# A change to a kernel

A Trainium2 kernel in raw Bass. Each change is traced through the code before it is run; then its result is given, and at the end why.

## The inputs

From the reference program:

~~~python
kernel_name = 'mk_adj_preln_d4_adj_r2_9f3f6d'
~~~

The reference program's inputs, by name, type and shape:

~~~text
x: float32 [8, 1024, 64]
adj: float32 [1024, 1024]
L0_gnn_H: float32 [1024, 64]
L0_gnn_W: float32 [64, 64]
L0_gnn_W_ind: float32 [64, 64]
L0_gnn_a_node: float32 [64]
L0_gnn_a_gn: float32 [64]
L0_gnn_a_ge: float32 [64]
L0_gnn_fcW: float32 [64, 128]
L0_gnn_fcb: float32 [128]
L0_gnn_av: float32 [128]
L1_gnn_W: float32 [64, 64]
L1_gnn_a: float32 [128]
L2_gnn_net_params: float32 [8192]
L3_gnn_Wh: float32 [8, 64, 128]
L3_gnn_bh: float32 [8, 128]
L3_gnn_W_out: float32 [1024, 64]
L3_gnn_b_out: float32 [64]
~~~

## The kernel

This version passes the check below. Parts that the changes do not touch are left out, as marked.

~~~python
from contextlib import ExitStack, contextmanager
import concourse.bass as bass
from concourse import mybir
ALU = mybir.AluOpType
ACT = mybir.ActivationFunctionType
F32 = mybir.dt.float32
F32R = mybir.dt.float32r
BF16 = mybir.dt.bfloat16
AX = mybir.AxisListType.X
P = 128
B, N, F = 8, 1024, 64
NT = N // P
HALF = N // 2
QUARTER = N // 4
HEADS, HID = 8, 128
# ... lines 16 to 20 left out
    def __init__(self, eng, sem, base=0):
        self.eng, self.sem, self.base, self.n = eng, sem, base, 0
# ... lines 23 to 28 left out
    before = nc.snapshot_sems()
# ... lines 30 to 34 left out
def layer_norm(nc, m, name, g):
    with ExitStack() as ctx:
# ... lines 37 to 50 left out
        loaded = nc.alloc_semaphore(name + "_loaded")
# ... lines 52 to 57 left out
        def _(sp):
            sp.wait_ge(cleared, len(g.clear))
            for place, src in g.loads:
                sp.dma_start(place, src).then_inc(loaded, 16)
            sp.wait_ge(loaded, 16 * len(g.loads))
        @block.vector
        def _(dve):
            link = Chain(dve, step)
            for q in range(parts):
                r = slice(q * rp, (q + 1) * rp)
                link(dve.tensor_reduce(mean[:, r], x[:, r, :], AX, ALU.add))
                link(dve.tensor_scalar(mean[:, r], mean[:, r], 1.0 / F, None, ALU.mult))
                dve.tensor_tensor(h[:, r, :], x[:, r, :],
                                  mean[:, r].unsqueeze(2).to_broadcast([P, rp, F]),
                                  ALU.subtract).then_inc(centred, 1)
            for q in range(parts):
                r = slice(q * rp, (q + 1) * rp)
                dve.wait_ge(squared, q + 1)
                ins = dve.tensor_reduce(var[:, r], sq[:, r, :], AX, ALU.add)
                link(ins)
            dve.tensor_scalar(var[:], var[:], 1.0 / F, EPS, ALU.mult, ALU.add).then_inc(var_ready, 1)
# ... lines 79 to 81 left out
            dve.scalar_tensor_tensor(out=h, in0=h, scalar=0.0,
                                     in1=var[:].unsqueeze(2).to_broadcast([P, rows, F]),
                                     op0=ALU.max, op1=ALU.mult)
        @block.scalar
        def _(act):
            for q in range(parts):
                r = slice(q * rp, (q + 1) * rp)
# ... lines 89 to 92 left out
def attention_pipeline(nc, m, ctx, name, vector_tiles):
    a = Mem()
    a.vector_tiles = vector_tiles
    def sb(n, shape, dt=F32):
        return ctx.enter_context(nc.sbuf_tensor(f"{name}_{n}", shape, dt))
    def sem(n):
        return nc.alloc_semaphore(f"{name}_{n}")
# ... lines 100 to 104 left out
    a.row_inv = sb("row_inv", [P, 2, NT])
    a.inv_cols = sb("inv_cols", [P, HALF])
    a.z = sb("z", [P, 2, HALF])
# ... lines 108 to 113 left out
    a.inv_ready = sem("inv_ready")
    a.inv_turned = sem("inv_turned")
    a.inv_copied = sem("inv_copied")
    a.z_ready = sem("z_ready")
    a.z_normed = sem("z_normed")
    return a
def pe_turn(pe, m, a, g, t, first):
    pe.wait_ge(a.exp_ready, g * NT + t + 1)
    for half in range(2):
        if not (first and t == 0):
            pe.wait_ge(a.copied[half], g * NT + t)
        for k in range(4):
            j = half * 4 + k
            ins = pe.transpose(m.ps_turn[:, half, k * P:(k + 1) * P],
                               a.weights[:, t % 3, j * P:(j + 1) * P], m.ident[:])
        ins.then_inc(a.turned[half], 1)
def pe_inverse_rows(pe, m, a, g, par):
    pe.wait_ge(a.inv_ready, g + 1)
    for t in range(NT):
        side, col = t // 2 % 2, t // 4 * QUARTER + t % 2 * P
        ins = pe.matmul(m.ps_misc[side * F:(side + 1) * F, 1, col:col + P],
                        a.row_inv[:, par, t:t + 1].to_broadcast([P, F]), m.ident[:],
                        start=True, stop=True)
    ins.then_inc(a.inv_turned, 1)
def pe_values(pe, m, a, g, half, js, values):
# ... lines 139 to 141 left out
    for j in js:
        for side in range(2):
            i = half * HALF + side * QUARTER
# ... lines 145 to 147 left out
    if half == 1 and js[-1] == NT - 1:
        ins.then_inc(a.z_ready, 1)
# ... lines 150 to 153 left out
def dve_mask(dve, m, a, g, par, t, scores, mask, first, alone=False):
# ... lines 155 to 159 left out
    dve.tensor_tensor_reduce(a.masked[:, t % 2, :], scores, mask, -1.0, HUGE, ALU.add, ALU.min,
# ... lines 161 to 167 left out
def dve_inverse(dve, m, a, g, par):
    dve.wait_ge(a.exp_ready, g * NT + NT)
    dve.reciprocal(a.row_inv[:, par, :], a.row_sum[:, par, :]).then_inc(a.inv_ready, 1)
def dve_normalise(dve, m, a, g, par):
    dve.wait_ge(a.z_ready, g + 1)
    dve.wait_ge(a.inv_copied, g + 1)
    dve.tensor_tensor(a.z[:, par, :], m.ps_misc[:, 0, :], a.inv_cols[:], ALU.mult)\
       .then_inc(a.z_normed, 1)
def act_exp(act, m, a, g, par, t, first):
# ... lines 177 to 179 left out
    act.activation(a.weights[:, t % 3, :], a.masked[:, t % 2, :], ACT.Exp, scale=-1.0,
# ... lines 181 to 193 left out
def split(nc, ctx, name, shape):
    return (ctx.enter_context(nc.sbuf_tensor(name + "_hi", shape, F32R)),
            ctx.enter_context(nc.sbuf_tensor(name + "_lo", shape, F32R)))
def empty_rows(nc, m):
    with ExitStack() as ctx:
# ... lines 199 to 212 left out
        def _(dve):
# ... lines 214 to 220 left out
            dve.tensor_scalar(sign[:], top[:], 0.0, -1.0, ALU.is_gt, ALU.mult).then_inc(found, 1)
            dve.wait_ge(found, 2)
            dve.wait_ge(counted, 1)
            dve.scalar_tensor_tensor(out=m.row_scale[:], in0=m.ps_score[:, 0, 0:NT * B]
                                     .rearrange("p (t b) -> p t b", b=B), scalar=0.0,
                                     in1=sign[:], op0=ALU.is_gt, op1=ALU.mult)
            dve.wait_ge(turned, 1)
            dve.tensor_scalar(m.marks[:], m.ps_score[:, 1, :], ZERO_COL, None, ALU.mult)
        @block.tensor
        def _(pe):
# ... lines 231 to 237 left out
            for t in range(NT):
                ins = pe.matmul(m.ps_score[:, 1, t * P:(t + 1) * P], zero[:, t, :], m.ident[:],
                                start=True, stop=True)
            ins.then_inc(turned, 1)
def last_attention(nc, m, w, d, x_saved):
    name = "hid"
    HEAD_UNITS = B * HEADS
    UNITS = HEAD_UNITS + B
    TILES = UNITS * NT
    Q = 32
    NB = N // Q
    RING = 4
    with ExitStack() as ctx:
        def sb(n, shape, dt=F32):
            return ctx.enter_context(nc.sbuf_tensor(f"{name}_{n}", shape, dt))
        def sem(n):
            return nc.alloc_semaphore(f"{name}_{n}")
# ... lines 255 to 263 left out
        row_inv = sb("row_inv", [P, 2, NT])
        inv_cols = sb("inv_cols", [P, P, NT])
        z = sb("z", [P, N])
        hidden = sb("hidden", [P, N])
        share = sb("share", [P, HALF])
        inv_rows = nc.dram_tensor("hid_inv_rows", (2, P, NT), F32).ap()
        row_space = nc.dram_tensor("hid_row_space", (2 * B, N, F), F32).ap()
        mark_rows = nc.dram_tensor("hid_mark_rows", (B, N), F32).ap()
        masks = sb("masks", [P, 2, N], BF16)
        x_in = wz[:].rearrange("p h d -> p (h d)").rearrange("p (k t f) -> p k t f", k=2, f=F)
        col_mask = sb("col_mask", [P, 2, N], BF16)
        col_flag = sb("col_flag", [P, B, NT], BF16)
# ... lines 276 to 283 stand in the diff
        gram_split = sem("gram_split")
        x_copied = sem("x_copied")
        rows_loaded = sem("rows_loaded")
        out_rows_loaded = sem("out_rows_loaded")
        weights_loaded = sem("weights_loaded")
        rows_saved = sem("rows_saved")
# ... lines 290 to 305 left out
        z_ready = sem("z_ready")
        z_normed = sem("z_normed")
        inv_ready = sem("inv_ready")
# ... lines 309 to 311 left out
        hidden_read = sem("hidden_read")
        hidden_done = sem("hidden_done")
        out_ready = sem("out_ready")
        out_taken = sem("out_taken")
        out_added = sem("out_added")
        rows_turned = sem("rows_turned")
        rows_back = sem("rows_back")
        flag_step = sem("flag_step")
        flags_ready = sem("flags_ready")
# ... lines 321 to 329 stand in the diff
        stored = sem("stored")
        def wide(lo):
            return m.ps_low[:, lo:lo + 2, :].rearrange("p a n -> p (a n)")
        def y_banks(g):
            return 0 if g == 0 else 2
        def prep_bank(n, k):
            return k if n == 0 else 1
        def batch_of(g):
            return g // HEADS if g < HEAD_UNITS else g - HEAD_UNITS
        def turn_back(p):
            if p % HEADS == 2 and HEADS < p < HEAD_UNITS + HEADS:
                return p // HEADS - 1
            return None
# ... lines 343 to 360 stand in the diff
                             allow_slow_non_contiguous=True).then_inc(col_stored, 16)
            def spread_flags(b):
# ... lines 363 to 368 stand in the diff
            def load_x(b):
                if b >= 2:
# ... lines 371 to 376 stand in the diff
            def store(b):
                sp.wait_ge(final_ready, b + 1)
                sp.dma_start(d["out"][:, :, b, :], x_in[:, b % 2, :, :]).then_inc(stored, 16)
            def load_marks(b):
                sp.dma_start(m.marks[:], mark_rows[b].rearrange("(a n) -> a n", a=1).to_broadcast([P, N]))\
                  .then_inc(marks_loaded, 16)
            sp.dma_start(mark_rows, m.marks[0:B, :]).then_inc(marks_stored, 16)
            for place, src in w.loads:
                sp.dma_start(place, src).then_inc(weights_loaded, 16)
# ... lines 386 to 395 stand in the diff
                    if g:
                        sp.wait_ge(z_normed, g)
                    sp.dma_start(inv_cols[:].rearrange("p i t -> p (i t)"),
                                 inv_rows[g % 2].rearrange("(a p) t -> a (p t)", a=1).to_broadcast([P, N]))\
                        .then_inc(inv_spread, 16)
                if g % HEADS == HEADS - 3 and g // HEADS + 1 < B:
                    sp.wait_ge(y_split, g + 3)
                    load_marks(g // HEADS + 1)
# ... lines 404 to 420 stand in the diff
                if HEAD_UNITS <= g < UNITS:
                    load_x(g - HEAD_UNITS)
                if HEAD_UNITS - 3 <= g < UNITS - 3:
                    spread_flags(g - HEAD_UNITS + 3)
            sp.wait_ge(stored, 16 * B)
        @block.tensor
        def _(pe):
            def turn_rows(n, part, bank):
                for k in range(4):
                    t = 4 * part + k
                    for c in range(2):
                        ins = pe.matmul(m.ps_low[c * F:(c + 1) * F, bank, k * P:(k + 1) * P],
                                        m.h[:, t, n, :], m.ident[:], start=True, stop=True)
                return ins
            def rows_of_out(b):
                pe.wait_ge(out_added, (HEADS - 1) * (b + 1))
                for t in range(NT):
                    c, k = t // 2, t % 2
                    ins = pe.matmul(m.ps_low[k * F:(k + 1) * F, 1, c * P:(c + 1) * P], m.h[:, t, b, :],
                                    m.ident[:], start=True, stop=True)
                ins.then_inc(rows_turned, 1)
            def project(g):
                if g >= HEAD_UNITS:
                    pe.wait_ge(rows_back, g - HEAD_UNITS + 1)
# ... lines 445 to 448 left out
                for half in range(2):
                    for k in range(2):
                        ins = pe.matmul(m.ps_low[:, y_banks(g) + half, :], gram[k][:, g % HEADS, :],
                                        xs[:, g // HEADS % 2, half * HALF:(half + 1) * HALF],
                                        start=(k == 0), stop=(k == 1))
                ins.then_inc(y_ready, 1)
            def score(i):
# ... lines 456 to 462 left out
                for half in range(2):
                    for k in range(2):
                        ins = pe.matmul(m.ps_score[:, i % 2, half * HALF:(half + 1) * HALF],
                                        xs[:, batch_of(g) % 2, t * P:(t + 1) * P],
                                        y[g % 2][k][:, half * HALF:(half + 1) * HALF],
                                        start=(k == 0), stop=(k == 1))
                ins.then_inc(scores_ready, 1)
            def values(g, part):
                if part == 0:
                    if g >= HEAD_UNITS:
                        pe.wait_ge(out_rows_loaded, 16 * P // Q * (g - HEAD_UNITS + 1))
                    elif g % HEADS == 0:
                        pe.wait_ge(rows_loaded, 16 * P // Q * (g // HEADS + 1))
                    pe.wait_ge(tile_turned, (g + 1) * NT)
                    if g:
                        pe.wait_ge(hidden_read, g)
                    if g + 2 < UNITS:
                        pe.wait_ge(y_copied, g + 3)
                for b in range(part * NB // 4, (part + 1) * NB // 4):
                    c = b % 2
                    for a in range(P // Q):
                        ins = pe.matmul(m.ps_low[c * F:(c + 1) * F, a, 0:NT * Q],
                                        x_rep[a * Q:(a + 1) * Q, batch_of(g) % 2, b, :],
                                        weights_t[a * Q:(a + 1) * Q, g % 2, b, :, :],
# ... lines 487 to 489 left out
            def head_out(g):
                pe.wait_ge(z_normed, g + 1)
                if g:
                    pe.wait_ge(out_taken, g)
                for half in range(2):
                    ins = pe.matmul(m.ps_low[:, half, :], wz[:, g % HEADS, :],
# ... lines 496 to 509 stand in the diff
                pe.wait_ge(z_ready, g + 2)
                for half in range(2):
                    ins = pe.matmul(m.ps_low[half * F:(half + 1) * F, 0, :], wo[:, g % HEADS, :],
                                    hidden[:, half * HALF:(half + 1) * HALF],
                                    start=True, stop=True)
                ins.then_inc(out_ready, 1)
# ... lines 516 to 519 left out
            for h in range(HEADS):
# ... lines 521 to 523 left out
                pe.matmul(m.ps_low[:, h % 2, 0:P], w2, w2, start=True, stop=True).then_inc(gram_ready, 1)
# ... lines 525 to 529 left out
            for g in range(UNITS + 2):
                n, u = g // HEADS + 1, g % HEADS
                for t in range(NT):
                    if g * NT + t + 2 < TILES:
                        score(g * NT + t + 2)
                    if t == 0:
                        if n < B and u in (4, 5):
                            pe.wait_ge(x_split, 2 * n + u - 3)
                        if g and turn_back(g - 1) is not None:
                            pe.wait_ge(rows_back, turn_back(g - 1) + 1)
# ... lines 540 to 543 left out
                    if 2 <= t < 6 and 1 <= g <= UNITS:
                        values(g - 1, t - 2)
                    if t == 6 and n < B and u in (3, 4):
                        pe.wait_ge(z_ready, g)
                        turn_rows(n, u - 3, prep_bank(n, u - 3)).then_inc(x_turned, 1)
                    if t == 6 and turn_back(g) is not None:
                        pe.wait_ge(z_ready, g)
                        rows_of_out(turn_back(g))
                    if t == 6 and 2 <= g < HEAD_UNITS + 2:
                        project_out(g - 2)
                    if t == 7 and g + 2 < UNITS:
                        if g:
                            pe.wait_ge(z_ready, g)
# ... lines 557 to 560 left out
        def _(dve):
            def split_rows(n, part):
                dve.wait_ge(x_hi_ready, 2 * n + part + 1)
                cols = slice(part * HALF, (part + 1) * HALF)
                dve.tensor_tensor(xs[F:P, n % 2, cols], m.ps_low[F:P, prep_bank(n, part), :],
                                  xs[F:P, n % 2, cols], ALU.subtract).then_inc(x_split, 1)
            def find_largest(b):
                dve.wait_ge(rows_back, b + 1)
                dve.tensor_reduce(largest[:, b, :], m.h[:, :, b, :], AX, ALU.max, apply_absolute_value=True)\
                   .then_inc(flag_step, 1)
            def build_mask(i):
                b, t = i // NT - HEAD_UNITS, i % NT
                if t == 0:
                    dve.wait_ge(col_spread, 16 * (b + 1))
# ... lines 575 to 578 left out
            def mask_tile(i):
# ... lines 580 to 583 left out
                if g < HEAD_UNITS:
                    mask, scale = m.mask[:, t, :], m.row_scale[:, t, g // HEADS:g // HEADS + 1]
                else:
                    b = g - HEAD_UNITS
                    dve.wait_ge(mask_built, b * NT + t + 1)
                    mask, scale = masks[:, t % 2, :], row_flag[:, b, t:t + 1]
                dve.tensor_tensor_reduce(ring[:, i % RING, :], m.ps_score[:, i % 2, :], mask, scale, HUGE,
                                         ALU.add, ALU.min,
                                         neg_max[:, g % 2, t:t + 1]).then_inc(masked_ready, 1)
            def turn_tile(i):
                g, t = i // NT, i % NT
                dve.wait_ge(exp_ready, i + 1)
                if t == 0 and g >= 2:
                    dve.wait_ge(values_ready, g - 1)
                dve.transpose(weights_t[:, g % 2, :, t, :],
                              ring[:, i % RING, :].rearrange("p (b j) -> p b j", j=Q)).then_inc(tile_turned, 1)
            def leaky(g):
                dve.wait_ge(hidden_read, g + 1)
# ... lines 602 to 610 stand in the diff
                dve.wait_ge(gram_hi, h + 1)
                dve.tensor_tensor(gram[1][:, h, :], m.ps_low[:, h % 2, 0:P], gram[0][:, h, :],
                                  ALU.subtract).then_inc(gram_split, 1)
            dve.wait_ge(x_copied, 16)
            mask_tile(0)
            mask_tile(1)
            for g in range(UNITS + 2):
                n, u = g // HEADS + 1, g % HEADS
                for t in range(NT):
# ... lines 620 to 626 left out
                    if t == 1 and 1 <= g <= UNITS:
# ... lines 628 to 630 left out
                    if t == 1 and g and turn_back(g - 1) is not None:
                        find_largest(turn_back(g - 1))
# ... lines 633 to 635 left out
        def _(act):
            def round_rows(n, part):
                act.wait_ge(x_turned, 2 * n + part + 1)
                act.copy(xs[:, n % 2, part * HALF:(part + 1) * HALF],
                         m.ps_low[:, prep_bank(n, part), :]).then_inc(x_hi_ready, 1)
            def round_y(g):
# ... lines 642 to 645 left out
                if g >= HEAD_UNITS:
                    act.copy(xs[0:F, g % 2, :], m.ps_low[0:F, 2:4, :].rearrange("p a n -> p (a n)"))
# ... lines 648 to 654 left out
            def exp_tile(i):
                g, t = i // NT, i % NT
                act.wait_ge(masked_ready, i + 1)
                act.activation(ring[:, i % RING, :], ring[:, i % RING, :], ACT.Exp, scale=-1.0,
                               bias=neg_max[:, g % 2, t:t + 1],
                               accum_out=row_sum[:, g % 2, t:t + 1]).then_inc(exp_ready, 1)
            def copy_z(g):
# ... lines 662 to 664 left out
                act.copy(z[:].rearrange("p (t a j) -> p a t j", t=NT, a=P // Q),
                         m.ps_low[:, :, 0:NT * Q].rearrange("p a (t j) -> p a t j", j=Q)).then_inc(z_ready, 1)
            def activate(g):
                act.wait_ge(hidden_ready, g + 1)
                if g:
                    act.wait_ge(out_ready, g)
                act.activation(hidden[:], wide(0), ACT.Identity, bias=bias[:, g % HEADS:g % HEADS + 1])\
                   .then_inc(hidden_read, 1)
            def final_activate(g):
                b = g - HEAD_UNITS
                act.wait_ge(hidden_ready, g + 1)
                act.wait_ge(out_ready, HEAD_UNITS)
# ... lines 677 to 684 stand in the diff
                if adds > 0:
                    act.wait_ge(out_added, adds)
                if g % HEADS == 0:
                    act.copy(m.h[:, :, g // HEADS, :], m.ps_low[:, 0, :].rearrange("p (t f) -> p t f", f=F))\
                        .then_inc(out_taken, 1)
                else:
                    act.copy(share[:], m.ps_low[:, 0, :]).then_inc(out_taken, 1)
            def take_rows(b):
                act.wait_ge(rows_turned, b + 1)
                act.copy(m.h[:, :, b, :].rearrange("p (h c) f -> p h c f", h=2),
                         m.ps_low[:, 1, :].rearrange("p (c h f) -> p h c f", h=2, f=F)).then_inc(rows_back, 1)
            round_rows(0, 0)
            round_rows(0, 1)
            for h in range(HEADS):
                act.wait_ge(gram_ready, h + 1)
                act.copy(gram[0][:, h, :], m.ps_low[:, h % 2, 0:P]).then_inc(gram_hi, 1)
# ... lines 701 to 703 left out
            for g in range(UNITS + 2):
                n, u = g // HEADS + 1, g % HEADS
                for t in range(NT):
                    if g < UNITS:
                        exp_tile(g * NT + t)
                    if t == 0 and g + 1 < UNITS:
# ... lines 710 to 714 left out
                    if t == 3 and HEAD_UNITS <= g + 1 < UNITS:
                        copy_lo(g + 1)
                    if t == 6 and 1 <= g <= UNITS:
# ... lines 718 to 720 left out
                    if t == 6 and turn_back(g) is not None:
                        take_rows(turn_back(g))
                    if t == 6 and n < B and u in (3, 4):
                        round_rows(n, u - 3)
                    if t == 7 and g + 2 < UNITS:
                        round_y(g + 2)
        @block.gpsimd
        def _(pool):
            def split_y(g):
                pool.wait_ge(y_copied, g + 1)
                pool.wait_ge(y_hi, g + 1)
                if g >= HEAD_UNITS:
                    pool.tensor_tensor(y[g % 2][1][:], y_wide[:], y[g % 2][0][:], ALU.subtract)\
# ... lines 734 to 737 left out
                pool.tensor_tensor(y_wide[:], y_wide[:], y[g % 2][0][:], ALU.subtract).then_inc(y_lo, 1)
                pool.wait_ge(y_lo, g + 1)
                pool.tensor_tensor(y[g % 2][1][:], y_wide[:], m.marks[:], ALU.add).then_inc(y_split, 1)
            def normalise(g):
                pool.wait_ge(z_ready, g + 1)
                pool.wait_ge(inv_spread, 16 * (g + 1))
                rows = z[:].rearrange("p (t i) -> p t i", t=NT)
                pool.tensor_tensor(rows, rows, inv_cols[:].rearrange("p i t -> p t i"), ALU.mult)\
                    .then_inc(z_normed, 1)
            def add_out(g):
                if g % HEADS == 0:
                    return
                adds = g - g // HEADS - 1
                pool.wait_ge(out_taken, g + 1)
                if adds > 0:
                    pool.wait_ge(out_added, adds)
# ... lines 754 to 768 stand in the diff
                    .then_inc(flags_ready, 1)
                pool.tensor_scalar(row_flag[:, b, :], largest[:, b, :], 0.0, -1.0, ALU.is_gt, ALU.mult)\
                    .then_inc(flags_ready, 1)
            def add_x(g):
                b = g - HEAD_UNITS
                link = Chain(pool, final_step, b)
                pool.wait_ge(hidden_read, g + 1)
                pool.wait_ge(x_in_loaded, 16 * (b + 1))
# ... lines 777 to 794 stand in the diff
def project(nc, m, ctx, name, weight, width, dests):
    turned = ctx.enter_context(nc.sbuf_tensor(name + "_turned", [P, B // 2, N], F32))
    ready = nc.alloc_semaphore(name + "_ready")
    copied = nc.alloc_semaphore(name + "_copied")
    done = nc.alloc_semaphore(name + "_done")
    taken = [nc.alloc_semaphore(f"{name}_taken{i}") for i in range(2)]
    with ExitStack() as inner:
# ... lines 802 to 804 left out
        def _(pe):
            for q in range(B // 2):
                if q >= 2:
                    pe.wait_ge(copied, q - 1)
                for t in range(NT):
                    ins = pe.transpose(m.ps_score[:, q % 2, t * P:(t + 1) * P],
                                       m.h[:, t, 2 * q:2 * q + 2, :].rearrange("p a f -> p (a f)"),
                                       m.ident[:])
# ... lines 813 to 842 left out
def mix(nc, m, ctx, name, values, finish, act_finish=None):
# ... lines 844 to 848 left out
    with ExitStack() as inner:
# ... lines 850 to 869 left out
        def _(dve):
            for t in range(NT):
                dve.wait_ge(rounded, t + 1)
                dve.tensor_tensor(lo[:, t, :], values(t), hi[:, t, :], ALU.subtract).then_inc(parted, 1)
# ... lines 874 to 876 left out
class Weights:
    def __init__(self, nc, ctx, name):
        self.nc, self.ctx, self.name, self.clear, self.loads = nc, ctx, name, [], []
    def buffer(self, n, shape):
        return self.ctx.enter_context(self.nc.sbuf_tensor(f"{self.name}_{n}", shape, F32))
# ... lines 882 to 935 left out
def graph_layer(nc, m, g):
    with ExitStack() as ctx:
        for r in range(2):
            with ExitStack() as part:
# ... lines 940 to 942 left out
                def finish(dve, t, ps):
# ... lines 944 to 947 left out
                    return dve.scalar_tensor_tensor(out=x, in0=ps, scalar=0.0, in1=x,
                                                    op0=ALU.max, op1=ALU.add)
                mix(nc, m, part, f"gl{r}_m", lambda t: zw[:, t, :, :].rearrange("p b f -> p (b f)"), finish)
def graph_attention_layer(nc, m, g):
    name = "gat"
    with ExitStack() as ctx:
        def sb(n, shape, dt=F32):
            return ctx.enter_context(nc.sbuf_tensor(f"{name}_{n}", shape, dt))
        def sem(n):
            return nc.alloc_semaphore(f"{name}_{n}")
# ... lines 958 to 961 left out
        with ExitStack() as prep:
# ... lines 963 to 966 left out
            def _(pe):
                rows = w_rows[:].rearrange("o a f -> o (a f)")
                pe.matmul(m.ps_misc[:, 0, 0:P], rows, a_cols[:, 1:2].to_broadcast([F, P]),
# ... lines 970 to 973 left out
            def _(dve):
# ... lines 975 to 977 left out
                for k in range(2):
                    half = slice(k * F, (k + 1) * F)
# ... lines 980 to 987 left out
        z_exp = sb("z_exp", [P, HALF])
# ... lines 989 to 998 left out
        def _(pe):
            def spread_e2(u):
                for half in range(2):
                    ins = pe.matmul(m.ps_score[:, u % 2, half * HALF:(half + 1) * HALF],
                                    a2_w[:, u % 2, :], x_t[:, u // 2, half * HALF:(half + 1) * HALF],
# ... lines 1004 to 1014 left out
            for u in range(B):
# ... lines 1016 to 1028 left out
                if u:
                    pe.wait_ge(a.z_normed, u)
# ... lines 1031 to 1036 left out
        def _(act):
# ... lines 1038 to 1047 left out
            def exp_z(u):
                act.wait_ge(a.z_normed, u + 1)
# ... lines 1050 to 1072 left out
        def _(dve):
# ... lines 1074 to 1084 left out
            def add(u):
# ... lines 1086 to 1110 left out
def hypergraph_layer(nc, m, g):
    name = "hyp"
    EN = F
    with ExitStack() as ctx:
        def sb(n, shape, dt=F32):
            return ctx.enter_context(nc.sbuf_tensor(f"{name}_{n}", shape, dt))
# ... lines 1117 to 1120 left out
        ones = sb("ones", [P, P])
# ... lines 1122 to 1138 left out
        with ExitStack() as part:
            def psb(n, shape, dt=F32):
                return part.enter_context(nc.sbuf_tensor(f"{name}_{n}", shape, dt))
            def sem(n):
                return nc.alloc_semaphore(f"{name}_{n}")
# ... lines 1144 to 1156 left out
            def _(pe):
# ... lines 1158 to 1163 left out
                for half in range(2):
                    cols = slice(half * HALF, (half + 1) * HALF)
# ... lines 1166 to 1170 left out
                for half in range(2):
                    cols = slice(half * HALF, (half + 1) * HALF)
# ... lines 1173 to 1203 left out
        with ExitStack() as part:
# ... lines 1205 to 1208 left out
            def psb(n, shape, dt=F32):
                return part.enter_context(nc.sbuf_tensor(f"{name}_{n}", shape, dt))
            def sem(n):
                return nc.alloc_semaphore(f"{name}_{n}")
# ... lines 1213 to 1224 left out
            def _(pe):
                def spread_scores(b):
                    if b >= 2:
                        pe.wait_ge(copied, b - 1)
                    for half in range(2):
                        cols = slice(half * HALF, (half + 1) * HALF)
# ... lines 1231 to 1289 left out
            def _(dve):
# ... lines 1291 to 1300 left out
                def scale(b):
                    dve.wait_ge(summed, b + 1)
                    dve.tensor_scalar(edge_rows[:, b, :], m.ps_misc[:, b % 2, 0:F],
                                      row_sum[:, b:b + 1], None, ALU.mult).then_inc(scaled, 1)
# ... lines 1305 to 1321 left out
        with ExitStack() as part:
            def psb(n, shape, dt=F32):
                return part.enter_context(nc.sbuf_tensor(f"{name}_{n}", shape, dt))
            def sem(n):
                return nc.alloc_semaphore(f"{name}_{n}")
# ... lines 1327 to 1330 left out
            hidden = psb("hidden", [P, B, P])
# ... lines 1332 to 1387 left out
            def _(dve):
# ... lines 1389 to 1393 left out
                dve.tensor_copy(rows_t[:].rearrange("p (a b) e -> p a (b e)", a=2),
                                m.ps_score[0:F, :, 0:HALF]).then_inc(copied, 1)
                dve.tensor_copy(elus_t[:].rearrange("p (a b) e -> p a (b e)", a=2),
                                m.ps_score[0:F, :, HALF:N]).then_inc(copied, 1)
# ... lines 1398 to 1414 left out
        with ExitStack() as part:
            def psb(n, shape, dt=F32):
                return part.enter_context(nc.sbuf_tensor(f"{name}_{n}", shape, dt))
            def sem(n):
                return nc.alloc_semaphore(f"{name}_{n}")
# ... lines 1420 to 1424 left out
            share = psb("share", [P, 4, B * F])
# ... lines 1426 to 1449 left out
            def _(pe):
                with pe.Fori(0, slot_count(pe)) as k:
# ... lines 1452 to 1456 left out
                    def row_pair(t):
                        pe.wait_ge(rows_taken, k * NT + max(t + 1, 3))
                        row, away = row_banks(t)
                        cols = slice(t * P, (t + 1) * P)
# ... lines 1461 to 1476 left out
            def _(act):
                with act.Fori(0, slot_count(act)) as k:
                    act.wait_ge(beta_asked, k + 1)
                    act.activation(beta[:], beta[:], ACT.Exp, scale=-1.0).then_inc(beta_exped, 1)
# ... lines 1481 to 1506 left out
            def _(dve):
# ... lines 1508 to 1515 left out
                with dve.Fori(0, slot_count(dve)) as k:
                    link = Chain(dve, step, 2 + k * steps)
                    dve.wait_ge(small_ready, k + 1)
                    dve.tensor_tensor(beta[:], small[:, :, B:2 * B], gate[:], ALU.add).then_inc(beta_asked, 1)
                    dve.wait_ge(coef_taken, k + 1)
                    link(dve.tensor_tensor(coef[:], small[:, :, 0:B], best[:], ALU.subtract))
                    dve.scalar_tensor_tensor(out=coef[:], in0=coef[:], scalar=0.0,
                                             in1=linked[:].unsqueeze(2).to_broadcast([P, NT, B]),
                                             op0=ALU.min, op1=ALU.mult).then_inc(coef_asked, 1)
# ... lines 1525 to 1527 left out
                    def scale_away(t):
# ... lines 1529 to 1531 left out
                        dve.tensor_tensor(by_batch(diff[:, t % 2, :]), by_batch(row_banks(t)[1]),
                                          along(beta, t), ALU.mult).then_inc(diff_ready, 1)
# ... lines 1534 to 1567 left out
def mix_pair(nc, m, name, neighbours, coef_sum, fc_w, fc_b, av):
    with ExitStack() as ctx:
        def sb(n, shape, dt=F32):
            return ctx.enter_context(nc.sbuf_tensor(f"{name}_{n}", shape, dt))
        def sem(n):
            return nc.alloc_semaphore(f"{name}_{n}")
# ... lines 1574 to 1584 left out
        def _(pe):
# ... lines 1586 to 1606 left out
            for b in range(B):
                q = b // 2
                for s in range(2):
# ... lines 1610 to 1613 left out
                    for half in range(2):
                        cols = slice(half * HALF, (half + 1) * HALF)
# ... lines 1616 to 1625 left out
        def _(act):
# ... lines 1627 to 1634 left out
            act.activation(first[:], first[:], ACT.Exp, scale=-1.0).then_inc(exped, 1)
        @block.vector
        def _(dve):
# ... lines 1638 to 1652 left out
            for b in range(B):
# ... lines 1654 to 1659 left out
                dve.tensor_tensor(apart[:, b % 2, :], tanhs[:, b % 2, 0, :], tanhs[:, b % 2, 1, :],
                                  ALU.subtract).then_inc(parted, 1)
# ... lines 1662 to 1674 left out
def load(nc, m, d):
    with ExitStack() as ctx:
# ... lines 1677 to 1680 left out
        def _(sp):
            for t in range(0, NT, 4):
                sp.dma_start(m.x[:, t:t + 4], d["x"][:, t:t + 4]).then_inc(x_loaded, 16)
            sp.wait_ge(x_loaded, 16 * (NT // 4))
        @block.gpsimd
        def _(pool):
            pool.memset(m.ident[:], 0.0).then_inc(zeroed, 1)
# ... lines 1688 to 1690 left out
def prepare_graph(nc, m, adj):
    with ExitStack() as ctx:
# ... lines 1693 to 1712 left out
        def _(dve):
            for t in range(NT):
                dve.tensor_scalar(m.mask[:, t, :], adj[:, t, :], 0.0, NEG, ALU.is_le, ALU.mult)
            dve.tensor_reduce(m.deg_inv[:], adj[:], AX, ALU.add).then_inc(summed, 1)
# ... lines 1717 to 1720 left out
def four_layers(nc, d, stages=None):
    with ExitStack() as ctx:
        m = Mem()
        def sb(n, shape, dt=F32):
            return ctx.enter_context(nc.sbuf_tensor(n, shape, dt))
# ... lines 1726 to 1729 left out
        m.ident = sb("ident", [P, P])
# ... lines 1731 to 1733 left out
        m.ps_low = ctx.enter_context(nc.psum_tensor("ps_low", [P, 4, HALF], F32))
# ... lines 1735 to 1798 left out
~~~

## The check

Each version is built for the chip and then run in the instruction-level simulator with its race detector on. The run must end, and the outputs must be finite and agree with the reference within bounds. A version can fail by a data race, a semaphore race, a deadlock, NaN or inf, wrong values, a read of memory that it has not written, or a refusal by the build. The simulator fills memory that was never written with NaN and refuses most reads of bytes that still belong to an earlier tile.

## Change 1, to the kernel above

~~~diff
--- before.py
+++ after.py
@@ -276,8 +276,10 @@
         row_flag = sb("row_flag", [P, B, NT])
         largest = sb("largest", [P, B, NT])
         fold = sb("fold", [P, F])
-        ones = sb("ones", [P, P], F32R)
-        out_bias = sb("out_bias", [P, F], F32R)
+        out_bias = sb("out_bias", [P, F])
+        shifted = sb("shifted", [P, NT, F])
+        inv_high = sb("inv_high", [P, 2, NT])
+        inv_low = sb("inv_low", [P, 2, NT])
         col_rows = nc.dram_tensor("hid_col_rows", (B, N), BF16).ap()
         gram_ready = sem("gram_ready")
         gram_hi = sem("gram_hi")
@@ -321,9 +323,11 @@
         col_stored = sem("col_stored")
         col_spread = sem("col_spread")
         mask_built = sem("mask_built")
-        bias_cleared = sem("bias_cleared")
         bias_loaded = sem("bias_loaded")
-        bias_ready = sem("bias_ready")
+        rows_shifted = sem("rows_shifted")
+        shifted_saved = sem("shifted_saved")
+        inv_step = sem("inv_step")
+        scales_ready = sem("scales_ready")
         x_in_loaded = sem("x_in_loaded")
         final_step = sem("final_step")
         final_ready = sem("final_ready")
@@ -343,18 +347,22 @@
         block = ctx.enter_context(nc.Block())
         @block.sync
         def _(sp):
-            def load_rows(k, loaded):
-                sp.dma_start(row_space[k].rearrange("(t p) f -> p t f", p=P), m.h[:, :, k % B, :])\
+            def load_rows(n):
+                sp.dma_start(row_space[n].rearrange("(t p) f -> p t f", p=P), m.h[:, :, n, :])\
                   .then_inc(rows_saved, 16)
-                sp.wait_ge(rows_saved, 16 * (k + 1))
+                sp.wait_ge(rows_saved, 16 * (n + 1))
+                replicate(n, rows_loaded)
+            def replicate(k, loaded):
                 for a in range(P // Q):
                     sp.dma_start(x_rep[a * Q:(a + 1) * Q, k % 2, :, :],
                                  row_space[k].rearrange("(b c) f -> c b f", c=Q)).then_inc(loaded, 16)
+            def save_shifted(b):
+                sp.wait_ge(rows_shifted, b + 1)
+                sp.dma_start(row_space[B + b].rearrange("(t p) f -> p t f", p=P), shifted[:])\
+                  .then_inc(shifted_saved, 16)
             def load_bias():
-                sp.wait_ge(bias_cleared, 1)
-                for k in range(2):
-                    sp.dma_start(share[k * Q:k * Q + 1, 0:F],
-                                 d["L3_gnn_b_out"].rearrange("(a f) -> a f", a=1)).then_inc(bias_loaded, 16)
+                sp.dma_start(out_bias[:], d["L3_gnn_b_out"].rearrange("(a f) -> a f", a=1).to_broadcast([P, F]))\
+                  .then_inc(bias_loaded, 16)
             def store_flags(b):
                 sp.wait_ge(flags_ready, 2 * b + 2)
                 sp.dma_start(col_rows[b].rearrange("(t p) -> p t", p=P), col_flag[:, b, :],
@@ -363,6 +371,8 @@
                 sp.wait_ge(col_stored, 16 * (b + 1))
                 if b >= 2:
                     sp.wait_ge(mask_built, (b - 1) * NT)
+                if b:
+                    sp.wait_ge(col_spread, 16 * b)
                 sp.dma_start(col_mask[:, b % 2, :],
                              col_rows[b].rearrange("(a n) -> a n", a=1).to_broadcast([P, N]))\
                     .then_inc(col_spread, 16)
@@ -371,6 +381,8 @@
                     sp.wait_ge(stored, 16 * (b - 1))
                 else:
                     sp.wait_ge(hidden_ready, HEAD_UNITS)
+                if b:
+                    sp.wait_ge(x_in_loaded, 16 * b)
                 sp.dma_start(x_in[:, b % 2, :, :],
                              x_saved.rearrange("p (t b f) -> p t b f", b=B, f=F)[:, :, b, :])\
                     .then_inc(x_in_loaded, 16)
@@ -386,10 +398,10 @@
             sp.dma_start(x_saved, m.x[:].rearrange("p t b f -> p (t b f)")).then_inc(x_copied, 16)
             sp.wait_ge(marks_stored, 16)
             load_marks(0)
-            load_rows(0, rows_loaded)
+            load_rows(0)
             load_bias()
             for g in range(UNITS + 2):
-                if g < UNITS:
+                if g < HEAD_UNITS:
                     sp.wait_ge(inv_ready, g + 1)
                     sp.dma_start(inv_rows[g % 2], row_inv[:, g % 2, :]).then_inc(inv_stored, 16)
                     sp.wait_ge(inv_stored, 16 * (g + 1))
@@ -404,17 +416,18 @@
                 if g % HEADS == 1 and g // HEADS + 1 < B:
                     if g >= HEADS:
                         sp.wait_ge(values_ready, g - 1)
-                    load_rows(g // HEADS + 1, rows_loaded)
+                    load_rows(g // HEADS + 1)
                 if g == HEAD_UNITS - 4:
-                    sp.wait_ge(rows_back, 1)
+                    sp.wait_ge(shifted_saved, 16)
                     sp.wait_ge(values_ready, HEAD_UNITS - HEADS)
-                    load_rows(B, out_rows_loaded)
+                    replicate(B, out_rows_loaded)
                 if HEAD_UNITS <= g < UNITS - 1:
                     b = g - HEAD_UNITS + 1
-                    sp.wait_ge(rows_back, b + 1)
+                    sp.wait_ge(shifted_saved, 16 * (b + 1))
                     sp.wait_ge(values_ready, g)
-                    load_rows(B + b, out_rows_loaded)
+                    replicate(B + b, out_rows_loaded)
                 if g and turn_back(g - 1) is not None:
+                    save_shifted(turn_back(g - 1))
                     store_flags(turn_back(g - 1))
                 if g >= HEAD_UNITS + 2:
                     store(g - HEAD_UNITS - 2)
@@ -496,14 +509,11 @@
                                     z[:, half * HALF:(half + 1) * HALF], start=True, stop=True)
                 ins.then_inc(hidden_ready, 1)
             def final_rows(g):
-                pe.wait_ge(bias_ready, 2)
-                pe.wait_ge(z_normed, g + 1)
+                pe.wait_ge(z_ready, g + 1)
                 pe.wait_ge(out_taken, HEAD_UNITS)
-                pe.matmul(m.ps_low[:, 0, :], ones[:],
-                          out_bias[:].unsqueeze(1).to_broadcast([P, NT, F]), start=True, stop=False)
                 for t in range(NT):
                     ins = pe.matmul(m.ps_low[:, 0, t * F:(t + 1) * F], z[:, t * P:(t + 1) * P], fold[:],
-                                    start=False, stop=(t == NT - 1))
+                                    start=True, stop=True)
                 ins.then_inc(hidden_ready, 1)
             def project_out(g):
                 pe.wait_ge(hidden_done, g + 1)
@@ -602,9 +612,17 @@
                 dve.scalar_tensor_tensor(out=hidden[:], in0=hidden[:], scalar=0.01, in1=hidden[:],
                                          op0=ALU.mult, op1=ALU.max).then_inc(hidden_done, 1)
             def invert(g):
-                if g >= 2:
+                if g >= HEAD_UNITS + 2:
+                    dve.wait_ge(hidden_read, g - 1)
+                elif g >= 2:
                     dve.wait_ge(inv_stored, 16 * (g - 1))
                 dve.reciprocal(row_inv[:, g % 2, :], row_sum[:, g % 2, :]).then_inc(inv_ready, 1)
+                if g >= HEAD_UNITS:
+                    dve.wait_ge(inv_ready, g + 1)
+                    dve.tensor_scalar(inv_high[:, g % 2, :], row_inv[:, g % 2, :], 0.99, None, ALU.mult)\
+                       .then_inc(scales_ready, 1)
+                    dve.tensor_scalar(inv_low[:, g % 2, :], row_inv[:, g % 2, :], 0.01, None, ALU.mult)\
+                       .then_inc(scales_ready, 1)
             split_rows(0, 0)
             split_rows(0, 1)
             for h in range(HEADS):
@@ -677,8 +695,14 @@
                 act.wait_ge(out_added, (HEADS - 1) * B)
                 if b:
                     act.wait_ge(final_ready, b)
-                act.activation(hidden[:, 0:HALF], m.ps_low[:, 0, :], ACT.Relu, scale=0.99)
-                act.activation(share[:], m.ps_low[:, 0, :], ACT.Identity, scale=0.01).then_inc(hidden_read, 1)
+                act.wait_ge(scales_ready, 2 * b + 2)
+                for t in range(NT):
+                    cols = slice(t * F, (t + 1) * F)
+                    act.activation(hidden[:, cols], m.ps_low[:, 0, cols], ACT.Relu,
+                                   scale=inv_high[:, g % 2, t:t + 1])
+                    ins = act.activation(share[:, cols], m.ps_low[:, 0, cols], ACT.Identity,
+                                         scale=inv_low[:, g % 2, t:t + 1])
+                ins.then_inc(hidden_read, 1)
             def take_out(g):
                 act.wait_ge(out_ready, g + 1)
                 adds = g - (g + HEADS - 1) // HEADS
@@ -754,15 +778,14 @@
                 out = m.h[:, :, g // HEADS, :]
                 pool.tensor_tensor(out, out, share[:].rearrange("p (t f) -> p t f", f=F), ALU.add)\
                     .then_inc(out_added, 1)
-            def spread_bias():
-                pool.tensor_scalar(ones[:], m.ident[:], 0.0, 1.0, ALU.mult, ALU.add)
-                pool.tensor_tensor(fold[:], m.ident[:, 0:F], m.ident[:, F:P], ALU.add)
-                pool.wait_ge(bias_loaded, 32)
-                pool.tensor_copy(out_bias[:], share[:, 0:F]).then_inc(bias_ready, 1)
-                pool.wait_ge(bias_ready, 1)
-                pool.tensor_tensor(out_bias[Q:2 * Q, :], share[Q:2 * Q, 0:F], out_bias[Q:2 * Q, :], ALU.subtract)\
-                    .then_inc(bias_ready, 1)
-                pool.wait_ge(bias_ready, 2)
+            def shift_rows(b):
+                if b == 0:
+                    pool.wait_ge(bias_loaded, 16)
+                else:
+                    pool.wait_ge(shifted_saved, 16 * b)
+                pool.wait_ge(rows_back, b + 1)
+                pool.tensor_tensor(shifted[:], m.h[:, :, b, :], out_bias[:].unsqueeze(1).to_broadcast([P, NT, F]),
+                                   ALU.add).then_inc(rows_shifted, 1)
             def find_empty(b):
                 pool.wait_ge(flag_step, b + 1)
                 pool.tensor_scalar(col_flag[:, b, :], largest[:, b, :], 0.0, NEG, ALU.is_equal, ALU.mult)\
@@ -777,18 +800,17 @@
                 x = x_in[:, b % 2, :, :].rearrange("p t f -> p (t f)")
                 link(pool.tensor_tensor(x, x, share[:], ALU.add))
                 pool.tensor_tensor(x, x, hidden[:, 0:HALF], ALU.add).then_inc(final_ready, 1)
-            pool.memset(share[:, 0:F], 0.0).then_inc(bias_cleared, 1)
+            pool.tensor_tensor(fold[:], m.ident[:, 0:F], m.ident[:, F:P], ALU.add)
             split_y(0)
             for g in range(UNITS + 2):
                 if g + 1 < UNITS:
                     split_y(g + 1)
-                if g == 1:
-                    spread_bias()
                 if g >= HEAD_UNITS + 2:
                     add_x(g - 2)
                 if g and turn_back(g - 1) is not None:
+                    shift_rows(turn_back(g - 1))
                     find_empty(turn_back(g - 1))
-                if 1 <= g <= UNITS:
+                if 1 <= g <= HEAD_UNITS:
                     normalise(g - 1)
                 if 2 <= g < HEAD_UNITS + 2:
                     add_out(g - 2)
~~~

### Trace

1. Hunks in diff order.
- Buffers: `ones` goes; `out_bias` becomes F32 [P,F]; `shifted`, `inv_high` and `inv_low` are new.
- Semaphores: `bias_cleared` and `bias_ready` go; `rows_shifted`, `shifted_saved`, `inv_step` (unused in printed lines) and `scales_ready` come.
- Sync: `load_rows` serves only k<B; `replicate`, `save_shifted` and a broadcast `load_bias` are new. `spread_flags` and `load_x` gain self-waits. The inverse DMAs stop at g=63. Output rows use `replicate(B+b)` without a save.
- PE: `final_rows` drops the bias matmul and the z_normed wait.
- DVE: `invert` adds two scalings.
- Act: the final activation uses per-tile scales.
- Pool: `spread_bias` becomes `shift_rows`, `fold` is written first, and normalise ends at g=63.

2. Arithmetic. The weighted sum of (x+bias) over row_sum gives mean plus bias. Then Relu(0.99·inv·v)+0.01·inv·v is leaky with slope 0.01, since inv is positive. `inv_high[:, g % 2, t:t+1]` is a [P,1] scale for rows of tile t, matching the columns `t*F:(t+1)*F`. Values agree.

3. Is `fold` ready for the PE without its own increment? Pool writes it first; each Q7 core works in order, and a later Pool completion needs all cores. `head_out` waited z_normed up to 64 on the PE, long after. `ident` is from an earlier block. That closes it.

4. `shifted` reuse. turn_back(p) is 0..7 at p=10,18,...,66, so `shift_rows(0)` runs at Pool g=11 and `shift_rows(7)` at g=67. For b>=1, `pool.wait_ge(shifted_saved, 16 * b)` stands before the write, and `sp.wait_ge(rows_shifted, b + 1)` before the save. Saves are therefore serial, and no shifted_saved threshold can be met by a wrong DMA. out_bias: one DMA, waited at 16 for b=0.

5. Deadlock through that pair? Sync g=11 waits z_normed 11, from Pool g=11 after `shift_rows(0)`, which needs rows_back 1 (Act g=10) and the bias. Next, `shift_rows(1)` at g=19 needs save 0, issued at sync g=11. At the end, sync g=70 needs shifted_saved 128, and save 7 is issued at g=67. No cycle in the printed lines.

6. Scales. `invert(66)` waits hidden_read 65, which is `final_activate(64)` done with slot 0. `invert(64)` and `invert(65)` wait inv_stored 16·63 and 16·64, and 64 stores exist. The scalings wait `inv_ready, g + 1` after the reciprocal. Act waits scales_ready 2 for b=0 and 16 for b=7, and DVE supplies exactly two per unit. Closed.

7. PSUM in `final_rows`: eight 64-column outputs in bank 0, each start=True. A start clears bits over the bank but no data, and nothing accumulates, so they stand. It waits `z_ready, g + 1` before writing; `final_activate` reads after hidden_ready, and `values(g+1)` waits hidden_read. Whether `copy_z` waits the PE's reading of z lies in lines left out; no verdict on that.

8. x_rep slots. k=8 at g=60 waits values_ready 56; slot 0 was last used by units 48..55. k=9 at g=64 waits values_ready 64, slot 1 last used by 56..63. k=10 at g=65 waits values_ready 65, slot 0 last used by unit 64. Buffer reuse is covered.

9. Now the completion count of those DMAs. Each `replicate` adds 4·16=64 to `out_rows_loaded`, and PE `values(g)` waits 64·(g-63). Can a wait be met by the next batch's increments? `replicate(9)` is issued in sync g=64 and `replicate(10)` in g=65. The latter waits shifted_saved 48, long satisfied, and values_ready 65. values_ready 65 shows `values(64)` ran, whose own wait was 64, that is `replicate(8)` only. Nothing says `replicate(9)` has landed. `values(65)` waits 128: 64 from k=8, three DMAs of k=9 and one of k=10 also make 128. Then an x_rep quarter of slot 1 is read while still being written.

10. What stood there before? `load_rows(B+b)` issued a save and waited `rows_saved, 16*(k+1)`, a wait on a DMA issued after the previous replication on the same queue. The Trainium skill says completion is not FIFO per issuing engine, and that two DMAs in flight sharing a semaphore can satisfy a wait early (DMA: Bandwidth & Descriptors). That was the only one between two replications, and it is now gone.

11. Does another wait in sync g=64 take its place? After `replicate(9)`: `load_x(0)` waits hidden_ready 64 and, with b=0, has no x_in_loaded wait. `spread_flags(3)` waits col_stored, mask_built 16, and col_spread 48, whose last DMA `spread_flags(2)` was issued in g=63, before `replicate(9)`. At g=65 `replicate(10)` comes before `load_x(1)`. No wait in g=64 on any DMA issued after `replicate(9)`. For 8 to 9, iterations 61..63 wait inv_stored of later DMAs; from g=66 on `load_x` waits `stored` of a store issued after that iteration's replicate. So pairs 9/10 and 10/11 are the bare ones.

12. The sister counters: `col_spread, 16*b` and `x_in_loaded, 16*b` now precede each new DMA, restoring for them exactly the order lost with rows_saved. `out_rows_loaded` has no such line. `stored` at g=66.. is waited by load_x at 16·(b-1), and 128 at the end is the full total. Fine.

13. Space: minus 512 for `ones`, plus 2048 and 128 per partition; a small growth, and the total cannot be formed. The Pool operands are all SBUF, and the DVE scalings are plain.

14. Weighing: data, slots and scales hold. The uncovered place is `out_rows_loaded`: the PE's wait for 128 can be met by increments of `replicate(10)` while `replicate(9)` is unfinished. The order is possible rather than certain in time, but a detector of semaphore races should report it whichever DMA lands first. The remaining doubt is whether the simulator counts same-queue DMAs as ordered. The forecast is a semaphore race.

Verdict before the run: it fails with a semaphore race (chance of passing: 35 in 100).

### Result

The version failed with a semaphore race.

~~~text
SemaphoreRace: PE (I-18715) waits for semaphore $105 hid_out_rows_loaded >= 128, which can be met by SP (I-6190) (incremented it to 80), SP (I-6191) (incremented it to 96), SP (I-6192) (incremented it to 112), SP (I-6193) (incremented it to 128) and also by SP (I-6202) (incremented it to 144), SP (I-6203) (incremented it to 160), SP (I-6204) (incremented it to 176), SP (I-6205) (incremented it to 192): on hardware the wait may pass after either.
~~~

## Trying a fix

Steps 9 to 11 found it: I-18715 is the `out_rows_loaded` wait for 128 in `values(65)`, I-6190 to I-6193 are `replicate(9)`, and I-6202 to I-6205 are `replicate(10)`. Each output batch after the first needs the preceding count, 64·b, complete before issue.

~~~diff
--- before.py
+++ after.py
@@ -425,4 +425,5 @@
                     b = g - HEAD_UNITS + 1
                     sp.wait_ge(shifted_saved, 16 * (b + 1))
+                    sp.wait_ge(out_rows_loaded, 16 * P // Q * b)
                     sp.wait_ge(values_ready, g)
                     replicate(B + b, out_rows_loaded)
~~~

Before `replicate(B + b)`, exactly 64·b has been issued for b = 1 to 7, so the wait is reachable and each later increment follows the counted ones. No bytes or increments are added, and no compute is waited for. The risk is a hidden second fault: the reuse of `z` rests on left-out lines of `copy_z`, and `col_stored` at 112 is awaited after `store_flags(7)`, though several waits on later DMAs stand between those stores. Chance of passing: 80 in 100.

The patched version passed the check.

The run confirms that waiting for 64·b before each further output replication closes the reported race, and shows no second fault; the patched version was not run on a chip. It cures the fault and gives up the overlap of two output batches. The run does not test pair 10/11 alone. `col_stored` has no wait of the same kind: between its batches sync waits for later DMAs, but not for the preceding flag store itself. `rows_loaded` does not need it. At g=8n+1 sync waits for `z_normed` 8n+1 before `load_rows(n + 1)`, and `normalise(8n)` follows `copy_z(8n)` and so the PE's wait in `values(8n)` for batch n. This takes it that `copy_z` waits for `values` in its left-out lines.

## Why change 1 failed

The deciding rule is on the Trainium skill's page on DMA: DMAs in flight that share a semaphore can satisfy a wait early, and completion is not FIFO per issuing engine.

Before the change two waits on DMAs issued after `replicate(9)`'s counterpart stood in between: `rows_saved` for the next save, and `inv_stored` at the head of g=65, under `if g < UNITS:`. The checker accepted them.

The trace in hindsight. The forecast before the run was right, and steps 9 and 11 decided it. One statement in step 10 is false: the wait on `rows_saved` was not "the only one between two replications". In the passing kernel `inv_stored` was also waited at the head of g=65, for a DMA issued after replication 9, and the change removed that wait too. The forecast does not suffer, because step 11 examines the waits that remain. Step 12 is false where it says that the self-waits restore "exactly the order lost with rows_saved": the `inv_stored` waits gave part of that order too. Step 7 left open whether `copy_z` waits for the PE's reading of z, as those lines are left out; the patched version has the same lines there and passed, which settles it for the simulator only. The doubt in step 14, whether the simulator orders DMAs of one queue, is settled for this pair: it does not. Step 11 also calls pair 10/11 bare; the message does not name it, and the added wait, 192 at b=3, covers it.

To carry over. When a change removes or moves a DMA and its wait from between two batches that increment one semaphore, check that the second batch's increments are ordered after the first batch's full count, or after the wait that counts only the first batch. A wait on the issuing queue for the first batch's full count is one way to get this.
